# A change to a kernel

A Trainium2 kernel in raw Bass. Each change is traced through the code before it is run; then its result is given, and at the end why.

## The inputs

From the reference program:

~~~python
kernel_name = 'mk_gnn_ffn_d1_gnn_r32_93b463'
~~~

The reference program's inputs, by name, type and shape:

~~~text
x: float32 [3125, 256]
src: int32 [50000]
dst: int32 [50000]
edge_attr_18: float32 [50000, 18]
L0_gnn_Wqkv: float32 [256, 512]
L0_gnn_bqkv: float32 [512]
L0_gnn_Wk_rpe: float32 [18, 128]
L0_gnn_bk_rpe: float32 [128]
L0_gnn_Wq_rpe: float32 [18, 128]
L0_gnn_bq_rpe: float32 [128]
L0_ffn_gamma: float32 [256]
L0_ffn_beta: float32 [256]
L0_ffn_Wr: float32 [256, 8]
L0_ffn_br: float32 [8]
L0_ffn_W1: float32 [8, 256, 512]
L0_ffn_b1: float32 [8, 512]
L0_ffn_W2: float32 [8, 512, 256]
L0_ffn_b2: float32 [8, 256]
~~~

## The kernel

This version passes the check below. Parts that the changes do not touch are left out, as marked.

~~~python
from contextlib import ExitStack
import concourse.bass as bass
from concourse import mybir
P = 128
ALU = mybir.AluOpType
ACT = mybir.ActivationFunctionType
F32 = mybir.dt.float32
BF16 = mybir.dt.bfloat16
I32 = mybir.dt.int32
U32 = mybir.dt.uint32
AX_X = mybir.AxisListType.X
LOW = -1.0e30
LN_EPS = 1e-5
DEN_EPS = 1e-16
def ge(engine, sem, count):
    if isinstance(count, int) and count <= 0:
        return
    engine.wait_ge(sem, count)
# ... lines 19 to 25 left out
def gnn_ffn(nc, x, src, dst, edge_attr, Wqkv, bqkv, Wk_rpe, bk_rpe, Wq_rpe, bq_rpe,
            gamma, beta, Wr, br, W1, b1, W2, b2, out):
    N, DIM = x.shape
    E, NA = edge_attr.shape
    DH = Wk_rpe.shape[1]
    D = 8
    H = DH // D
# ... lines 33 to 35 left out
    KW = PARTS * DH // 2
    KV = KW + DIM
    KD = DIM // P
    NX, _, HID = W1.shape
    MH = HID // P
    NB = -(-N // P)
    TAIL = N - (NB - 1) * P
    SHIFT = 7
    EP = 125
    EC = E // EP
    TB = 8
    NBATCH = EC // TB
    assert EP * EC == E and NBATCH * TB == EC and NBATCH == 2 * NB
    G = 4
# ... lines 50 to 55 left out
    F_T, F_S, F_B, F_EA = 0, 1, 2, 3
    AUG = NA + 1
    STK = 6 * AUG
    RW = F_EA + STK // 2
    LEAD = G
    DVA = DV + 1
    AW = H * DVA
# ... lines 63 to 65 left out
    CB = 5
# ... lines 67 to 81 left out
    with ExitStack() as ctx:
        where = [ctx]
        def sb(name, shape, dt=F32):
            return where[0].enter_context(nc.sbuf_tensor(name, shape, dt))
        def sem(name):
            return ctx.enter_context(nc.semaphore(name))
        bank = [ctx.enter_context(nc.psum_tensor(f"bank{n}", [P, 512], F32)) for n in range(8)]
        ident = sb("ident", [P, P])
        identb = sb("identb", [P, P], BF16)
# ... lines 91 to 107 left out
        s_i = sb("s_i", [EP, EC], I32)
        t_i = sb("t_i", [EP, EC], I32)
        s_f = sb("s_f", [EP, EC])
        b_f = sb("b_f", [EP, EC])
        ea_raw = sb("ea_raw", [EP, EC * NA])
        hiA = sb("hiA", [EP, EC, NB], BF16)
        loB = [sb(f"loB{n}", [EP, TB, P], BF16) for n in range(2)]
        loBT = [sb(f"loBT{n}", [P, TB, P]) for n in range(2)]
        cnt = [sb(f"cnt{n}", [P, TB, NB]) for n in range(2)]
        picked = sb("picked", [EP, TB, NB])
        same = sb("same", [EP, TB, EP], BF16)
        within = sb("within", [EP, TB])
        prior = sb("prior", [EP, TB])
        pos = [sb(f"pos{n}", [EP, TB], I32) for n in range(2)]
        recb = [sb(f"recb{n}", [EP, TB, RW]) for n in range(2)]
# ... lines 123 to 130 left out
        gid = sb("gid", [1, NG])
        gle = sb("gle", [1, NG, NB], BF16)
        gblk = sb("gblk", [1, NG])
        Wqkv_s = sb("Wqkv_s", [P, KD, 2 * DH + DIM])
        bias = sb("bias", [P, 2 * DH + DIM])
        wraw = sb("wraw", [STK, 2 * DH])
        wpart = [sb(f"wpart{n}", [STK, 2 * DH], BF16) for n in range(PARTS)]
        wres = sb("wres", [STK, 2 * DH])
        wmask = sb("wmask", [STK, 4])
        wsum = [sb(f"wsum{n}", [STK, 2 * DH]) for n in range(2)]
        eres = [sb(f"eres{n}", [EP, TB, NA]) for n in range(2)]
        qk32 = sb("qk32", [P, 2 * DH])
        qkres = sb("qkres", [P, 2 * DH])
        qkp = sb("qkp", [P, PARTS, 2 * DH], BF16)
# ... lines 145 to 151 stand in the diff
        xsq = sb("xsq", [P, NB])
        sort.close()
        where[0] = ctx
        W1s = sb("W1s", [P, KD, NX * HID])
        attn = ExitStack()
        where[0] = attn
        rec = [sb(f"rec{n}", [P, G, RW]) for n in range(RING)]
        before = [sb(f"before{n}", [P, 1]) for n in range(RING)]
        kv = [sb(f"kv{n}", [P, G, KV]) for n in range(RING)]
        oh = [sb(f"oh{n}", [P, G, P], BF16) for n in range(2)]
        oh32 = [sb(f"ohw{n}", [P, G, P]) for n in range(RING)]
        new = [sb(f"new{n}", [P, G]) for n in range(2)]
        newr = [sb(f"newr{n}", [P, G, H]) for n in range(2)]
        ohT = [sb(f"ohT{n}", [P, GS], BF16) for n in range(2)]
# ... lines 166 to 222 left out
        tiles_f = sb("tiles_f", [P, NX])
        tzero = sb("tzero", [P, NX])
        tincl = sb("tincl", [P, NX])
        tbase = sb("tbase", [P, NX])
        tle = sb("tle", [BR, NT, NX])
        texp = sb("texp", [BR, NT])
        routing.close()
        where[0] = ffn
        xt = [sb(f"xt{n}", [P, DIM]) for n in range(TR)]
        xtT = [sb(f"xtT{n}", [P, KD, P]) for n in range(TR)]
        hid = [sb(f"hid{n}", [P, HID]) for n in range(TR)]
        hidT = [sb(f"hidT{n}", [P, HID]) for n in range(TR)]
        yt = [sb(f"yt{n}", [P, DIM]) for n in range(TR)]
# ... lines 236 to 242 stand in the diff
            wstk recb_const e1_ready e2_ready eres_ready e3_ready lead_done qk_chain qkp1 qkp2 qkp3 qtab_ready
            qk_done ke_ready prod_done c_ready ct_done fw_ready sm_ready dlt_ready dbuf_ready smt_done diff_ready dT_ready
            f_done fac_ready w_exp w_ready seg_done acc_scaled acc_done init_ready
            ex_w ex_small hb_raw rowc hb_chain hbst_ready prep prep_act norm_ready hnT_done xnT_ready logit_done router router_ready
            route route_pe route_act slot_ready filled zrows_ready sent0 xt_ready0 xt_ready1 xt_ready2 tx_done xt_copied sel_ready
            h_done gelu_done th_done hT_copied y_done y_copied stored0 stored1 stored2
            yg_ready0 yg_ready1 yg_ready2 yg_ready3 yg_ready4 combined out_done""".split()
        S = {}
        for n in names:
            if n not in S:
                S[n] = sem(n)
        ROUTE = 34
        PREP, HALF = 6 * CB + 7, 2 * CB + 5
# ... lines 256 to 280 left out
        def after_sort(engine):
            engine.wait_ge(S["scat0"], 8 * TB * NBATCH)
            engine.wait_ge(S["scat1"], 8 * TB * NBATCH)
            engine.wait_ge(S["kv_stored"], 32 * NB)
# ... lines 285 to 288 left out
        def _(sp):
            sp.dma_start(s_i[:, :], src.rearrange("(p c) -> p c", c=EC)).then_inc(S["in_src"], 16)
            sp.dma_start(t_i[:, :], dst.rearrange("(p c) -> p c", c=EC)).then_inc(S["in_ea"], 16)
# ... lines 292 to 296 left out
            sp.dma_start(ea_raw[:, :], edge_attr.rearrange("(p c) a -> p (c a)", c=EC)).then_inc(S["in_ea"], 16)
# ... lines 298 to 303 left out
            sp.wait_ge(S["pad_ready"], 4)
            for f in range(NSLOT // P // PADG):
                sp.dma_start(rec_fill[f], padrec[:, :, :].rearrange("p j r -> p (j r)")).then_inc(S["pad_done"], 16)
            sp.dma_start(rec_dram[NSLOT:NSLOT + LEAD, :], padrec[0:LEAD, 0, :]).then_inc(S["pad_done"], 16)
            with sp.Fori(0, NB - 1) as t:
                sp.wait_ge(S["qkp3"], t + 1)
                sp.dma_start(kv_dram[bass.ds(t * P, P), KW:KV], kvrow[:, :]).then_inc(S["kv_stored"], 16)
                sp.dma_start(kv_dram[bass.ds(t * P, P), 0:KW].bitcast(BF16).rearrange("n (a c) -> n a c", c=DH),
                             qkp[:, :, DH:2 * DH]).then_inc(S["kv_stored"], 16)
            sp.wait_ge(S["qkp3"], NB)
            sp.dma_start(kv_dram[(NB - 1) * P:N, KW:KV], kvrow[0:TAIL, :]).then_inc(S["kv_stored"], 16)
            sp.dma_start(kv_dram[(NB - 1) * P:N, 0:KW].bitcast(BF16).rearrange("n (a c) -> n a c", c=DH),
                         qkp[0:TAIL, :, DH:2 * DH]).then_inc(S["kv_stored"], 16)
            after_sort(sp)
            def load_ahead():
# ... lines 319 to 321 left out
                sp.dma_start(routed_dram.rearrange("(t p) d -> p t d", p=P), zrows[:, None, :].to_broadcast([P, NT, DIM]))\
                    .then_inc(S["filled"], 16)
            def load_records(g, k, i):
# ... lines 325 to 328 left out
                for tile, source, a, b in ((rec[k][:, :, :].rearrange("p j r -> p (j r)"), rec_groups, 0, G * RW),
                                           (before[k][:, :], rec_before, B_S, B_S + 1)):
                    one = source[g][:, a:b] if isinstance(g, int) else source[bass.ds(g, 1)].rearrange("g p r -> (g p) r")[:, a:b]
                    sp.dma_start(tile, one, allow_slow_non_contiguous=True).then_inc(S[f"rec_ready{k}"], 16)
                if isinstance(g, int) and g == RING - 1:
# ... lines 334 to 348 left out
            def load_tile(t, k, i):
                ge(sp, S["tx_done"], t - TR + 1)
                sp.dma_start(xt[k][:, :], routed_dram[bass.ds(t * P, P), :]).then_inc(S[f"xt_ready{k}"], 16)
            def store_tile(t, k):
                sp.wait_ge(S["y_copied"], t + 1)
                sp.dma_start(results_dram[bass.ds(t * P, P), :], yt[k][:, :]).then_inc(S[f"stored{k}"], 16)
            def load_store(t, k, i):
                load_tile(t, k, i)
                if not isinstance(t, int) or t >= TR:
# ... lines 358 to 370 left out
        def _(pool):
# ... lines 372 to 376 left out
            nc.gpsimd.memset(ident[:, :], 0.0).then_inc(S["consts"], 1)
# ... lines 378 to 383 left out
            nc.gpsimd.affine_select(out=ident[:, :], in_=ident[:, :], compare_op=ALU.not_equal, fill=1.0, base=0,
# ... lines 385 to 390 left out
            nc.gpsimd.memset(padrec[:, :, :], 0.0).then_inc(S["pad_ready"], 1)
            pool.wait_ge(S["pad_ready"], 1)
            nc.gpsimd.memset(padrec[:, :, F_S:F_B + 1], -1.0).then_inc(S["pad_ready"], 3)
# ... lines 394 to 404 left out
            pool.wait_ge(S["pad_done"], 16 * (NSLOT // P // PADG + 1))
            def scatter(i, k):
                if isinstance(i, int):
# ... lines 408 to 418 left out
            def gather(g, k, i):
                if isinstance(g, int):
# ... lines 421 to 455 left out
        def _(dve):
# ... lines 457 to 462 left out
            V.memset(zrow[:, :], 0.0).then_inc(S["init_ready"], 1)
            dve.wait_ge(S["in_src"], 16)
            V.tensor_copy(s_f[:, :], s_i[:, :]).then_inc(S["chain"], 1)
            V.tensor_scalar(pos[0][:, :], s_i[:, 0:TB], 0, None, ALU.logical_shift_right).then_inc(S["chain"], 1)
            dve.wait_ge(S["chain"], 2)
            V.tensor_scalar(loBT[0][0:EP, 0:4, 0:100].bitcast(I32), s_i[:, :].rearrange("p (a b) -> p a b", a=4), P - 1, None,
                            ALU.bitwise_and).then_inc(S["chain"], 1)
            V.tensor_scalar(loBT[1][0:EP, 0:4, 0:100].bitcast(I32), s_i[:, :].rearrange("p (a b) -> p a b", a=4), SHIFT, None,
                            ALU.logical_shift_right).then_inc(S["chain"], 1)
            dve.wait_ge(S["chain"], 4)
            V.tensor_copy(b_f[:, :].rearrange("p (a b) -> p a b", a=4), loBT[0][0:EP, 0:4, 0:100].bitcast(I32)).then_inc(S["chain"], 1)
            dve.wait_ge(S["consts"], 9)
            V.tensor_copy(identb[:, :], ident[:, :]).then_inc(S["identb_ready"], 1)
# ... lines 476 to 481 stand in the diff
                V.tensor_tensor(hiA[:, a * w:(a + 1) * w, :], iota[0:EP, None, 0:NB].to_broadcast([EP, w, NB]),
                                loBT[0][0:EP, 4 + a, 0:100, None].to_broadcast([EP, w, NB]), ALU.is_equal).then_inc(S["a_ready"], 1)
            def onehot(i, k):
                first = i * TB
                cols = b_f[:, first:first + TB] if isinstance(i, int) else b_f[:, bass.ds(first, TB)]
                return V.tensor_tensor(loB[k][:, :, :], iota[0:EP, None, :].to_broadcast([EP, TB, P]),
                                       cols.unsqueeze(2).to_broadcast([EP, TB, P]), ALU.is_equal)
            def pass1(i, k):
                ge(dve, S["hist"], i - 1)
                onehot(i, k).then_inc(S["onehot"], 1)
            batches(dve, pass1)
            dve.wait_ge(S["hist"], NBATCH)
            V.tensor_copy(tot[:, :], bank[7][:, 0:NB]).then_inc(S["tot_sb"], 1)
            dve.wait_ge(S["base_mm"], 1)
            V.tensor_scalar(bsum[:, :], bank[7][:, 64:64 + NB], float(GS - 1), None, ALU.add).then_inc(S["chain"], 1)
            dve.wait_ge(S["chain"], 7)
            V.tensor_copy(ngrp_i[:, :], bsum[:, :]).then_inc(S["chain"], 1)
            dve.wait_ge(S["chain"], 8)
            V.tensor_scalar(ngrp_i[:, :], ngrp_i[:, :], GSHIFT, None, ALU.logical_shift_right).then_inc(S["chain"], 1)
            dve.wait_ge(S["chain"], 9)
            V.tensor_copy(ngrp[:, :], ngrp_i[:, :]).then_inc(S["chain"], 1)
            dve.wait_ge(S["chain"], 10)
            V.tensor_tensor_scan(incl[:, :], ngrp[:, :], zrow[:, :], 0.0, ALU.add, ALU.add).then_inc(S["chain"], 1)
            dve.wait_ge(S["chain"], 11)
            V.tensor_tensor(excl[:, :], incl[:, :], ngrp[:, :], ALU.subtract).then_inc(S["chain"], 1)
# ... lines 507 to 511 left out
            V.tensor_tensor(gle[:, :, :], incl[0:1, None, :].to_broadcast([1, NG, NB]), gid[:, :, None].to_broadcast([1, NG, NB]), ALU.is_le).then_inc(S["chain"], 1)
            dve.wait_ge(S["chain"], 13)
            V.tensor_reduce(gblk[:, :], gle[:, :, :], AX_X, ALU.add).then_inc(S["chain"], 1)
            dve.wait_ge(S["chain"], 14)
            V.tensor_scalar(blk_i[:, :], gblk[:, :], float(NB - 1), None, ALU.min).then_inc(S["blk_ready"], 1)
            dve.wait_ge(S["moments"], 2 * NB + 1)
            V.tensor_scalar(std[:, :], xsq[:, :], 1.0 / DIM, LN_EPS, ALU.mult, ALU.add).then_inc(S["lnchain"], 1)
            dve.wait_ge(S["lnchain"], 2)
            V.reciprocal(rstd[:, :], std[:, :]).then_inc(S["lnchain"], 1)
            dve.wait_ge(S["in_w"], 32)
            V.tensor_scalar(bias[:, 0:DH], bias[:, 0:DH], SCALE, None, ALU.mult).then_inc(S["lnchain"], 1)
            V.tensor_scalar(Wqkv_s[:, :, 0:DH], Wqkv_s[:, :, 0:DH], SCALE, None, ALU.mult).then_inc(S["lnchain"], 1)
            dve.wait_ge(S["lnchain"], 5)
            def normalize(t):
                ge(dve, S["xT_done"], t)
                V.tensor_scalar(xl[:, :], xs[:, bass.ds(t, 1), :].rearrange("p a d -> p (a d)"),
                                negmean[:, bass.ds(t, 1)], rstd[:, bass.ds(t, 1)],
                                ALU.add, ALU.mult).then_inc(S["normed"], 1)
            def projected(t):
                dve.wait_ge(S["qkv_done"], t + 1)
                ge(dve, S["kv_stored"], 32 * t)
                V.tensor_tensor(kvrow[:, :], bank[7][:, 2 * DH:2 * DH + DIM], bias[:, 2 * DH:2 * DH + DIM], ALU.add)
                V.tensor_tensor(qk32[:, :], bank[7][:, 0:2 * DH], bias[:, 0:2 * DH], ALU.add).then_inc(S["table_ready"], 1)
            def second_rest(t):
                dve.wait_ge(S["qkp1"], t + 1)
                V.tensor_tensor(qkres[:, :], qk32[:, :], qkp[:, 0, :], ALU.subtract).then_inc(S["qk_chain"], 1)
            def third_rest(t):
                dve.wait_ge(S["qkp2"], t + 1)
                V.tensor_tensor(qkp[:, 2, :], qkres[:, :], qkp[:, 1, :], ALU.subtract).then_inc(S["qkp3"], 1)
            def lo_onehot(i, k):
                ge(dve, S["loB_used"], i - 1)
                onehot(i, k).then_inc(S["loB_ready"], 1)
            def counts(i, k):
                dve.wait_ge(S["loB_used"], i + 1)
                ge(dve, S["lk_done"], i)
                for j in range(TB):
                    nxt = cnt[k][:, j + 1, :] if j + 1 < TB else cnt[1 - k][:, 0, :]
                    V.tensor_tensor(nxt, cnt[k][:, j, :], bank[k][:, j * NB:(j + 1) * NB], ALU.add).then_inc(S["cnt_ready"], 1)
                    dve.wait_ge(S["cnt_ready"], i * TB + (j + 1))
            def after_first_part(i, k):
                raw = ea_raw[:, bass.ds(i * (TB * NA), TB * NA)].rearrange("p (j a) -> p j a", a=NA)
                parts = recb[k][:, :, F_EA:RW].bitcast(BF16).rearrange("p j (b a) -> p j b a", a=AUG)
                dve.wait_ge(S["e1_ready"], i + 1)
                V.tensor_tensor(eres[k][:, :, :], raw, parts[:, :, 0, 0:NA], ALU.subtract).then_inc(S["eres_ready"], 1)
            def third_part(i, k):
                parts = recb[k][:, :, F_EA:RW].bitcast(BF16).rearrange("p j (b a) -> p j b a", a=AUG)
                dve.wait_ge(S["e2_ready"], i + 1)
                V.tensor_tensor(parts[:, :, 2, 0:NA], eres[k][:, :, :], parts[:, :, 1, 0:NA], ALU.subtract)\
                    .then_inc(S["e3_ready"], 1)
            def slots(i, k):
                dve.wait_ge(S["sbc_done"], i + 1)
                for j in range(TB):
                    col = s_f[:, i * TB + j:i * TB + j + 1] if isinstance(i, int) else s_f[:, bass.ds(i * TB + j, 1)]
                    V.scalar_tensor_tensor(same[:, j, :], bank[4 + j // 4][0:EP, (j % 4) * P:(j % 4) * P + EP], col,
                                           lower[0:EP, 0:EP], ALU.is_equal, ALU.mult,
                                           accum_out=within[:, j:j + 1]).then_inc(S["within_ready"], 1)
                dve.wait_ge(S["lk_done"], i + 1)
                V.tensor_tensor(picked[:, :, :], bank[6][0:EP, 0:TB * NB].rearrange("p (j a) -> p j a", a=NB),
                                hiA[:, bass.ds(i * TB, TB), :], ALU.mult).then_inc(S["pos_chain"], 1)
                dve.wait_ge(S["pos_chain"], 2 * i + 1)
                V.tensor_reduce(prior[:, :], picked[:, :, :], AX_X, ALU.add).then_inc(S["pos_chain"], 1)
                dve.wait_ge(S["pos_chain"], 2 * i + 2)
                dve.wait_ge(S["within_ready"], TB * (i + 1))
                ge(dve, S[f"scat{k}"], (i - k) * (8 * TB))
# ... lines 576 to 599 stand in the diff
            pair(NB - 1)
            dve.wait_ge(S["in_small"], 64 * (STK // AUG))
            dve.wait_ge(S["recb_const"], 9)
            for n in range(PARTS):
                left = wraw if n == 0 else wres
                V.tensor_copy(wpart[n][:, :], left[:, :]).then_inc(S["wstk"], 1)
                dve.wait_ge(S["wstk"], 2 * n + 1)
                V.tensor_tensor(wres[:, :], left[:, :], wpart[n][:, :], ALU.subtract).then_inc(S["wstk"], 1)
                dve.wait_ge(S["wstk"], 2 * n + 2)
            V.tensor_scalar(wmask[:, 2:3], wmask[:, 0:1], -1.0, 1.0, ALU.mult, ALU.add).then_inc(S["wstk"], 1)
            V.tensor_tensor(wmask[:, 3:4], wmask[:, 0:1], wmask[:, 1:2], ALU.subtract).then_inc(S["wstk"], 1)
            dve.wait_ge(S["wstk"], 2 * PARTS + 2)
            V.tensor_scalar(wsum[0][:, :], wpart[0][:, :], wmask[:, 2:3], None, ALU.mult).then_inc(S["wstk"], 1)
            dve.wait_ge(S["wstk"], 2 * PARTS + 3)
# ... lines 614 to 621 left out
            def onehots(g, k, i):
# ... lines 623 to 632 left out
                V.tensor_scalar(newr[k % 2][:, :, :], new[k % 2][:, :, None].to_broadcast([P, G, H]), LOW, None, ALU.mult)\
# ... lines 634 to 643 left out
            def maxima(g, k):
                dve.wait_ge(S["pen_ready"], g + 1)
                dve.wait_ge(S["ct_done"], g + 1)
                first = isinstance(g, int) and g == 0
# ... lines 648 to 655 left out
                if not first:
                    V.tensor_tensor(dlt[:, :], before_it, segm[:, 0:1], ALU.subtract).then_inc(S["dlt_ready"], 1)
# ... lines 658 to 660 left out
            def shifts(g, k):
                dve.wait_ge(S["smt_done"], g + 1)
                V.tensor_tensor(diff[k][:, :, :].rearrange("p j h -> p (j h)"), cc[k % 2][:, :, :].rearrange("p j h -> p (j h)"),
                                bank[6][:, 0:G * H], ALU.subtract).then_inc(S["diff_ready"], 1)
                V.tensor_copy(dT[k][:, :], bank[6][:, G * H:G * H + H]).then_inc(S["dT_ready"], 1)
            def weighted(g, k):
                dve.wait_ge(S["w_exp"], g + 1)
                V.tensor_tensor(wv[k % 2][:, :, :, 0:DV],
                                kv[k][:, :, KW:KV].rearrange("p j (h d) -> p j h d", d=DV),
                                wv[k % 2][:, :, :, DV:DVA].to_broadcast([P, G, H, DV]), ALU.mult).then_inc(S["w_ready"], 1)
            def accumulate(g, k):
                here = dve.value_load(blk_i[0:1, bass.ds(g, 1)], min_val=0, max_val=NB - 1)
                mine = acc[:, bass.ds(here * AW, AW)]
                dve.wait_ge(S["fac_ready"], g + 1)
                ge(dve, S["acc_done"], g)
                V.tensor_tensor(mine.rearrange("p (h d) -> p h d", d=DVA), mine.rearrange("p (h d) -> p h d", d=DVA),
                                fac[k][:, :, None].to_broadcast([P, H, DVA]), ALU.mult).then_inc(S["acc_scaled"], 1)
# ... lines 678 to 683 left out
            def step(g, k, i):
                inner = not isinstance(g, int)
# ... lines 686 to 698 left out
            def stepper(sem, turn, c, each):
# ... lines 700 to 703 left out
                def settle():
                    if isinstance(c, int):
# ... lines 706 to 710 left out
            def norms(c):
                did, settle, n = stepper(S["prep"], prep_turn, c, PREP)
                heads = acc[:, bass.ds(c * (CB * AW), CB * AW)].rearrange("p (q d) -> p q d", d=DVA)
                xc = xs[:, bass.ds(c * CB, CB), :].rearrange("p q d -> p (q d)")
                def block_of(table, q):
                    return table[:, bass.ds(c * CB + q, 1), :].rearrange("p a d -> p (a d)")
                def moments(table):
# ... lines 718 to 728 left out
                did(V.tensor_tensor(att[:, :].rearrange("p (q d) -> p q d", d=DV), heads[:, :, 0:DV],
                                    den[:, :, None].to_broadcast([P, CB * H, DV]), ALU.mult))
# ... lines 731 to 733 left out
                moments(xs)
# ... lines 735 to 738 left out
                for q in range(CB):
                    did(V.tensor_scalar(block_of(hn, q), block_of(xs, q), cmv[:, q, 0:1], crstd[:, q:q + 1], ALU.subtract, ALU.mult))
                settle()
                moments(hn)
# ... lines 743 to 745 left out
                for q in range(CB):
                    ins = V.tensor_scalar(block_of(hn, q), block_of(hn, q), cmv[:, q, 0:1], crstd[:, q:q + 1], ALU.subtract, ALU.mult)
# ... lines 748 to 751 left out
            def router(c):
                did, settle, n = stepper(S["router"], router_turn, c, 2 * CB + 3)
                dve.wait_ge(S["logit_done"], c + 1)
                did(V.tensor_tensor(lg[:, :, :], bank[5][:, 0:CB * NX].rearrange("p (q e) -> p q e", e=NX),
                                    br_s[:, None, :].to_broadcast([P, CB, NX]), ALU.add))
# ... lines 757 to 763 left out
                did(V.tensor_copy(tops[:, bass.ds(c * CB, CB), :], top[:, :, 0:TOP]))
                did(V.tensor_copy(topf[:, bass.ds(c * (CB * TOP), CB * TOP)].rearrange("p (q n) -> p q n", n=TOP), topi[:, :, 0:TOP]))
# ... lines 766 to 777 left out
            route(V.tensor_tensor(hit[:, :, :], topf[:, None, :].to_broadcast([P, NX, NC]),
                                  iota[:, 0:NX, None].to_broadcast([P, NX, NC]), ALU.is_equal))
            route(V.tensor_tensor(e1[:, :], tops[:, :, 1], tops[:, :, 0], ALU.subtract))
# ... lines 781 to 788 left out
            route(V.tensor_tensor(tbase[:, :], tincl[:, :], tiles_f[:, :], ALU.subtract))
            route(V.tensor_tensor(place[:, :, :].rearrange("p e c -> p (e c)"), upto[:, :, :].rearrange("p e c -> p (e c)"),
                                  bank[6][:, 0:NX * NC], ALU.subtract))
            route(V.tensor_tensor(place2[:, :, :].rearrange("p e c -> p (e c)"), place[:, :, :].rearrange("p e c -> p (e c)"),
                                  bank[7][:, 0:NX * NC], ALU.add))
            route(V.scalar_tensor_tensor(place[:, :, :], tbase[:, :, None].to_broadcast([P, NX, NC]), float(P), place2[:, :, :],
# ... lines 795 to 798 left out
            route(V.tensor_tensor(tle[:, :, :], tincl[0:BR, None, :].to_broadcast([BR, NT, NX]),
                                  iota[0:BR, 0:NT, None].to_broadcast([BR, NT, NX]), ALU.is_le))
# ... lines 801 to 809 left out
            for n in range(PARTS):
                route(V.tensor_copy(hbpart[n][:, :], left[:, :]))
                if n + 1 < PARTS:
                    route(V.tensor_tensor(hbres[n][:, :], left[:, :], hbpart[n][:, :], ALU.subtract))
                    left = hbres[n]
            route(V.tensor_tensor(rowm[:, 3:4], rowm[:, 0:1], rowm[:, 1:2], ALU.subtract))
# ... lines 816 to 824 left out
            def choose(t, k):
                ge(dve, S["y_done"], t - TR + 1)
                V.tensor_copy(selw[k][:, :], sel[:, bass.ds(t, 1)].to_broadcast([BR, P])).then_inc(S["sel_ready"], 1)
# ... lines 828 to 836 left out
            def results(t, k, i):
                copy_hidden(t, k)
                if not isinstance(t, int) or t + 1 < NT:
# ... lines 840 to 842 left out
            with dve.Fori(0, NCH) as c:
                for k in range(CB):
                    b = c * CB + k
                    xb = xs[:, bass.ds(b, 1), :].rearrange("p a d -> p (a d)")
                    dve.wait_ge(S[f"yg_ready{k}"], 16 * TOP * (c + 1))
                    V.scalar_tensor_tensor(xb, yg[k][:, 0, :], w0[:, bass.ds(b, 1)], xb, ALU.mult, ALU.add).then_inc(S["combined"], 1)
                    dve.wait_ge(S["combined"], TOP * b + 1)
                    V.scalar_tensor_tensor(xb, yg[k][:, 1, :], w1[:, bass.ds(b, 1)], xb, ALU.mult, ALU.add).then_inc(S["combined"], 1)
        @block.scalar
        def _(act):
            A = nc.scalar
            act.wait_ge(S["in_x"], 32)
            with act.Fori(0, NB) as t:
                A.activation(off[:, :], xs[:, bass.ds(t, 1), :].rearrange("p a d -> p (a d)"), ACT.Copy,
                             accum_out=xsum[:, bass.ds(t, 1)]).then_inc(S["moments"], 1)
                act.wait_ge(S["moments"], t + 1)
            A.activation(negmean[:, :], xsum[:, :], ACT.Copy, scale=-1.0 / DIM).then_inc(S["moments"], 1)
            act.wait_ge(S["moments"], NB + 1)
            with act.Fori(0, NB) as t:
                A.activation(off[:, :], xs[:, bass.ds(t, 1), :].rearrange("p a d -> p (a d)"), ACT.Square,
                             bias=negmean[:, bass.ds(t, 1)], accum_out=xsq[:, bass.ds(t, 1)]).then_inc(S["moments"], 1)
                act.wait_ge(S["moments"], t + NB + 2)
            act.wait_ge(S["lnchain"], 1)
            A.activation(std[:, :], std[:, :], ACT.Sqrt).then_inc(S["lnchain"], 1)
            def copy_xT(t):
                act.wait_ge(S["xT_done"], t + 1)
                ge(act, S["qkv_done"], t)
                A.activation(xlT[:, :], bank[3][:, 0:DIM], ACT.Copy).then_inc(S["xT_copied"], 1)
            def first_part(t):
                act.wait_ge(S["table_ready"], t + 1)
                ge(act, S["kv_stored"], 32 * t)
                A.activation(qkp[:, 0, :], qk32[:, :], ACT.Copy).then_inc(S["qkp1"], 1)
            def second_part(t):
                act.wait_ge(S["qk_chain"], t + 1)
                A.activation(qkp[:, 1, :], qkres[:, :], ACT.Copy).then_inc(S["qkp2"], 1)
            def keep_queries(t):
                act.wait_ge(S["qkp3"], t + 1)
                A.activation(q_tab[:, bass.ds(t, 1), :, :].rearrange("p t a c -> p (t a) c"), qkp[:, :, 0:DH], ACT.Copy)\
                    .then_inc(S["qtab_ready"], 1)
            act.wait_ge(S["in_ea"], 32)
# ... lines 883 to 894 stand in the diff
                A.activation(recb[k][:, :, F_B:F_B + 1].rearrange("p j r -> p (j r)"), b_f[:, bass.ds(i * TB, TB)], ACT.Copy)
                raw = ea_raw[:, bass.ds(i * (TB * NA), TB * NA)].rearrange("p (j a) -> p j a", a=NA)
                parts = recb[k][:, :, F_EA:RW].bitcast(BF16).rearrange("p j (b a) -> p j b a", a=AUG)
                for b in (0, 3, 5):
                    ins = A.activation(parts[:, :, b, 0:NA], raw, ACT.Copy)
                ins.then_inc(S["e1_ready"], 1)
# ... lines 901 to 919 stand in the diff
                A.activation(ohT[k % 2][:, :], bank[0][:, :].bitcast(BF16)[:, 0:GS], ACT.Copy).then_inc(S["oht_copied"], 1)
                act.wait_ge(S["tr_ea"], g + 1)
                A.activation(eaT[k % 2][:, :], bank[1][0:STK, :].bitcast(BF16)[:, 0:GS], ACT.Copy).then_inc(S["eat_copied"], 1)
                act.wait_ge(S["tr_s"], g + 1)
                ge(act, S["sm_ready"], g - RING + 1)
                A.activation(pen[k][:, 0:GS], bank[2][0:H, :], ACT.Copy).then_inc(S["pen_ready"], 1)
                ge(act, S["seg_done"], g - RING + 1)
                A.activation(oh32[k][:, :, :], oh[k % 2][:, :, :], ACT.Copy).then_inc(S["oh32_ready"], 1)
            def keys(g, k):
                act.wait_ge(S["qk_done"], g + 1)
                ge(act, S["prod_done"], 2 * g)
                for a in range(2):
                    ins = A.activation(ke[:, 2 * a:2 * a + 2, :],
                                       bank[3 + a][:, :].rearrange("p (j c) -> p j c", c=2 * DH)[:, :, DH:2 * DH], ACT.Copy)
                ins.then_inc(S["ke_ready"], 1)
            def exps(g, k):
                act.wait_ge(S["diff_ready"], g + 1)
                ge(act, S["seg_done"], g - 1)
                A.activation(wv[k % 2][:, :, :, DV], diff[k][:, :, :], ACT.Exp).then_inc(S["w_exp"], 1)
            def factor(g, k):
                act.wait_ge(S["f_done"], g + 1)
                A.activation(fac[k][:, :], bank[6][:, 0:H], ACT.Exp).then_inc(S["fac_ready"], 1)
# ... lines 942 to 947 left out
            def step(g, k, i):
                inner = not isinstance(g, int)
# ... lines 950 to 957 left out
            def roots(c):
                for n in range(2):
                    act.wait_ge(S["prep"], c * PREP + (HALF if n == 0 else PREP - CB))
                    A.activation(cstd[:, :], cstd[:, :], ACT.Sqrt).then_inc(S["prep_act"], 1)
            def normed_turned(c):
                act.wait_ge(S["hnT_done"], c + 1)
                ge(act, S["logit_done"], c)
                for k in range(KD):
                    A.activation(xnT[:, k, 0:4 * P], bank[k][:, :], ACT.Identity, scale=gamT[:, k:k + 1], bias=betT[:, k:k + 1])
                    ins = A.activation(xnT[:, k, 4 * P:CB * P], bank[2][:, k * P:(k + 1) * P], ACT.Identity,
# ... lines 968 to 975 left out
            A.activation(e1[:, :], e1[:, :], ACT.Exp).then_inc(S["route_act"], 1)
            def copy_tile(t, k):
                act.wait_ge(S["tx_done"], t + 1)
                ge(act, S["h_done"], t - TR + 1)
                for a in range(KD):
                    ins = A.activation(xtT[k][:, a, :], bank[0][:, a * P:(a + 1) * P], ACT.Identity,
                                       scale=gamT[:, a:a + 1], bias=betT[:, a:a + 1])
                ins.then_inc(S["xt_copied"], 1)
            def gelu(t, k):
                act.wait_ge(S["h_done"], t + 1)
                ge(act, S["th_done"], t - TR + 1)
                A.activation(hid[k][:, :], bank[1 + k][:, :], ACT.Gelu).then_inc(S["gelu_done"], 1)
# ... lines 988 to 990 left out
            def activate(t, k, i):
                inner = not isinstance(t, int)
# ... lines 993 to 998 left out
        def _(pe):
            T = nc.tensor
# ... lines 1001 to 1003 left out
            def histogram(i, k):
                pe.wait_ge(S["onehot"], i + 1)
                for j in range(TB):
                    mm = T.matmul(bank[7][:, 0:NB], loB[k][:, j, :],
                                  hiA[:, bass.ds(i * TB + j, 1), :].rearrange("p a n -> p (a n)"),
                                  start=(isinstance(i, int) and i == 0 and j == 0),
                                  stop=(isinstance(i, int) and i == NBATCH - 1 and j == TB - 1), skip_group_check=True)
                mm.then_inc(S["hist"], 1)
# ... lines 1012 to 1014 left out
            T.matmul(bank[7][:, 64:64 + NB], ones[:, :], tot[:, :], start=True, stop=True, skip_group_check=True)
            T.matmul(bank[7][:, 128:128 + NB], upper[:, :], tot[:, :], start=True, stop=True,
                     skip_group_check=True).then_inc(S["base_mm"], 1)
            pe.wait_ge(S["in_w"], 32)
            def turn_x(t):
                pe.wait_ge(S["normed"], t + 1)
                ge(pe, S["xT_copied"], t)
                for a in range(KD):
                    mm = T.transpose(bank[3][:, a * P:(a + 1) * P], xl[:, a * P:(a + 1) * P], ident[:, :])
                mm.then_inc(S["xT_done"], 1)
            def project(t):
                pe.wait_ge(S["xT_copied"], t + 1)
                ge(pe, S["table_ready"], t)
                for a in range(KD):
                    mm = T.matmul(bank[7][:, :], xlT[:, a * P:(a + 1) * P], Wqkv_s[:, a, :],
                                  start=(a == 0), stop=(a == KD - 1))
                mm.then_inc(S["qkv_done"], 1)
            pe.wait_ge(S["identb_ready"], 2)
            pe.wait_ge(S["base_ready"], 2)
            def tile_counts(i, k):
                pe.wait_ge(S["loB_ready"], i + 1)
                ge(pe, S["cnt_ready"], (i - 1) * TB)
                ge(pe, S["loBT_ready"], i)
                for j in range(TB):
                    T.matmul(bank[k][:, j * NB:(j + 1) * NB], loB[k][:, j, :],
                             hiA[:, bass.ds(i * TB + j, 1), :].rearrange("p a n -> p (a n)"),
                             start=True, stop=True, skip_group_check=True)
                for j in range(TB):
                    mm = T.transpose(bank[2][:, :].bitcast(BF16)[:, j * P:j * P + EP], loB[k][:, j, :], identb[0:EP, 0:EP])
# ... lines 1044 to 1054 stand in the diff
                pe.wait_ge(S["cnt_ready"], (i + 1) * TB)
                ge(pe, S["pos_chain"], 2 * i)
                for j in range(TB):
                    mm = T.matmul(bank[6][0:EP, j * NB:(j + 1) * NB], loBT[k][:, j, 0:EP], cnt[k][:, j, :],
                                  start=True, stop=True, skip_group_check=True)
# ... lines 1060 to 1075 stand in the diff
            pair(0)
            with pe.Fori(1, NB - 1) as i:
                pair(i)
            pair(NB - 1)
            after_sort(pe)
            pe.wait_ge(S["wstk"], 2 * PARTS + 5)
            pe.wait_ge(S["blk_ready"], 1)
            pe.wait_ge(S["qtab_ready"], NB)
            def turn_edges(g, k, i):
                pe.wait_ge(S["oh_ready"], g + 1)
                ge(pe, S["oht_copied"], g)
                for j in range(G):
                    mm = T.transpose(bank[0][:, :].bitcast(BF16)[:, j * P:(j + 1) * P], oh[k % 2][:, j, :], identb[:, :])
                mm.then_inc(S["tr_oh"], 1)
                pe.wait_ge(S[f"rec_ready{k}"], 32 * i + 32)
                ge(pe, S["eat_copied"], g)
                for j in range(G):
                    mm = T.transpose(bank[1][0:STK, :].bitcast(BF16)[:, j * P:(j + 1) * P], rec[k][:, j, F_EA:RW].bitcast(BF16),
                                     identb[:, :])
                mm.then_inc(S["tr_ea"], 1)
                pe.wait_ge(S["newr_ready"], g + 1)
                ge(pe, S["pen_ready"], g)
                for j in range(G):
                    mm = T.transpose(bank[2][0:H, j::G], newr[k % 2][:, j, :], ident[:, :])
                mm.then_inc(S["tr_s"], 1)
            def queries_keys(g, k, i):
                here = pe.value_load(blk_i[0:1, bass.ds(g, 1)], min_val=0, max_val=NB - 1)
# ... lines 1103 to 1106 left out
                for j in range(G):
                    o = bank[3 + j // 2][:, (j % 2) * 2 * DH:(j % 2 + 1) * 2 * DH]
                    T.matmul(o, eaT[k % 2][:, j * P:(j + 1) * P], Wrpe[:, :], start=True, stop=False, skip_group_check=True)
                    for a in range(PARTS):
                        T.matmul(o[:, 0:DH], ohT[k % 2][:, j * P:(j + 1) * P],
                                 q_tab[:, bass.ds(here, 1), a, :].rearrange("p b c -> p (b c)"), start=False, stop=False,
                                 skip_group_check=True)
                    for a in range(PARTS):
                        mm = T.matmul(o[:, DH:2 * DH], identb[:, :], kv[k][:, j, 0:KW].bitcast(BF16)[:, a * DH:(a + 1) * DH],
                                      start=False, stop=(a == PARTS - 1), skip_group_check=True)
                mm.then_inc(S["qk_done"], 1)
            def turn_scores(g, k):
                pe.wait_ge(S["c_ready"], g + 1)
                ge(pe, S["fw_ready"], g)
                for j in range(G):
                    mm = T.transpose(bank[5][0:H, j::G], cc[k % 2][:, j, :], ident[:, :])
                mm.then_inc(S["ct_done"], 1)
            def turn_maxima(g, k):
                if isinstance(g, int):
# ... lines 1126 to 1130 left out
                for j in range(G):
                    T.transpose(bank[6][:, j * H:(j + 1) * H], segm[:, j::G], ident[0:H, 0:H])
                T.transpose(bank[6][:, G * H:(G + 1) * H], dbuf[:, :], ident[0:H, 0:H]).then_inc(S["smt_done"], 1)
            def growth(g, k):
                pe.wait_ge(S["dT_ready"], g + 1)
                pe.wait_ge(S["oh32_ready"], g + 1)
                T.matmul(bank[6][:, 0:H], oh32[k][:, 0, :], dT[k][:, :], start=True, stop=True,
                         skip_group_check=True).then_inc(S["f_done"], 1)
            def segment_sums(g, k):
                pe.wait_ge(S["w_ready"], g + 1)
                ge(pe, S["acc_done"], g)
                for j in range(G):
                    mm = T.matmul(bank[7][:, 0:AW], oh32[k][:, j, :], wv[k % 2][:, j, :, :].rearrange("p h d -> p (h d)"),
                                  start=(j == 0), stop=(j == G - 1))
                mm.then_inc(S["seg_done"], 1)
# ... lines 1146 to 1151 left out
            def step(g, k, i):
                inner = not isinstance(g, int)
# ... lines 1154 to 1167 left out
            def turn_normed(c):
                pe.wait_ge(S["norm_ready"], c + 1)
                ge(pe, S["xnT_ready"], c)
                for k in range(KD):
                    for q in range(CB):
                        o = bank[k][:, q * P:(q + 1) * P] if q < 4 else bank[2][:, k * P:(k + 1) * P]
                        mm = T.transpose(o, hn[:, c * CB + q, k * P:(k + 1) * P], ident[:, :])
                mm.then_inc(S["hnT_done"], 1)
            def logits(c):
                pe.wait_ge(S["xnT_ready"], c + 1)
                ge(pe, S["router"], (c - 1) * (2 * CB + 3) + 1)
                for q in range(CB):
                    for k in range(KD):
                        mm = T.matmul(bank[5][:, q * NX:(q + 1) * NX], xnT[:, k, q * P:(q + 1) * P], Wr_s[:, k, :],
                                      start=(k == 0), stop=(k == KD - 1), skip_group_check=True)
                mm.then_inc(S["logit_done"], 1)
# ... lines 1184 to 1187 left out
            T.matmul(bank[6][:, 0:NX * NC], ones[:, :], hit[:, :, :].rearrange("p e c -> p (e c)"), start=True, stop=True)
            T.matmul(bank[7][:, 0:NX * NC], upper[:, :], hit[:, :, :].rearrange("p e c -> p (e c)"), start=True, stop=True)\
# ... lines 1190 to 1192 left out
            def turn_tile(t, k, i):
                pe.wait_ge(S[f"xt_ready{k}"], 16 * i + 16)
                ge(pe, S["xt_copied"], t)
                for a in range(KD):
                    mm = T.transpose(bank[0][:, a * P:(a + 1) * P], xt[k][:, a * P:(a + 1) * P], ident[:, :])
                mm.then_inc(S["tx_done"], 1)
            def expert_of(t):
                return pe.value_load(texp_i[0:1, bass.ds(t, 1)], min_val=0, max_val=NX - 1)
            def hidden(t, k):
# ... lines 1202 to 1205 left out
                T.matmul(bank[1 + k][:, :], selw[k][:, :], hbst[:, 0:HID], start=True, stop=False)
                for a in range(KD):
                    mm = T.matmul(bank[1 + k][:, :], xtT[k][:, a, :], W1s[:, a, bass.ds(ex * HID, HID)],
                                  start=False, stop=(a == KD - 1))
                mm.then_inc(S["h_done"], 1)
            def turn_hidden(t, k):
                pe.wait_ge(S["gelu_done"], t + 1)
                ge(pe, S["hT_copied"], t)
                for m in range(MH):
                    mm = T.transpose(bank[4][:, m * P:(m + 1) * P], hid[k][:, m * P:(m + 1) * P], ident[:, :])
                mm.then_inc(S["th_done"], 1)
            def output(t, k):
# ... lines 1218 to 1220 left out
                T.matmul(bank[5 + k][:, 0:DIM], selw[k][:, :], hbst[:, HID:HB], start=True, stop=False)
                for m in range(MH):
                    mm = T.matmul(bank[5 + k][:, 0:DIM], hidT[k][:, m * P:(m + 1) * P], W2s[:, m, bass.ds(ex * DIM, DIM)],
                                  start=False, stop=(m == MH - 1))
                mm.then_inc(S["y_done"], 1)
# ... lines 1226 to 1228 left out
            def multiply(t, k, i):
                inner = not isinstance(t, int)
# ... lines 1231 to 1256 left out
~~~

## The check

Each version is built for the chip and then run in the instruction-level simulator with its race detector on. The run must end, and the outputs must be finite and agree with the reference within bounds. A version can fail by a data race, a semaphore race, a deadlock, NaN or inf, wrong values, a read of memory that it has not written, or a refusal by the build. The simulator fills memory that was never written with NaN and refuses most reads of bytes that still belong to an earlier tile.

## Change 1, to the kernel above

~~~diff
--- before.py
+++ after.py
@@ -145,7 +145,7 @@
         xl = sb("xl", [P, DIM])
         xlT = sb("xlT", [P, DIM])
         kvrow = sb("kvrow", [P, DIM])
-        srcs = [sb(f"srcs{n}", [EP, TB]) for n in range(2)]
+        srcb = sb("srcb", [EP, EC, 2], BF16)
         off = sb("off", [P, DIM])
         xsum = sb("xsum", [P, NB])
         negmean = sb("negmean", [P, NB])
@@ -236,7 +236,7 @@
         yg = [sb(f"yg{n}", [P, TOP, DIM]) for n in range(CB)]
         ffn.close()
         names = """in_src in_x in_ea in_w in_small consts identb_ready a_ready onehot hist totals tot_sb base_mm chain base_ready blk_ready
-            pad_ready pad_done lnchain normed xT_done xT_copied qkv_done table_ready kv_stored src_ready moments
+            pad_ready pad_done lnchain normed xT_done xT_copied qkv_done table_ready kv_stored moments
             loB_ready loB_used sbc_done loBT_ready cnt_chain cnt_ready lk_done within_ready within_ready pos_chain pos_ready recb_ready
             scat0 scat1
             rec_ready0 rec_ready1 rec_ready2 rec_ready3 kv_ready0 kv_ready1 kv_ready2 kv_ready3 oh_ready new_ready newr_ready tr_oh tr_ea tr_s oh32_ready oht_copied eat_copied pen_ready
@@ -476,6 +476,8 @@
             V.tensor_copy(iotab[:, :], iota[:, :]).then_inc(S["identb_ready"], 1)
             a_cols = loBT[0][0:EP, 4:8, 0:100]
             V.tensor_copy(a_cols, loBT[1][0:EP, 0:4, 0:100].bitcast(I32)).then_inc(S["chain"], 1)
+            V.tensor_copy(srcb[:, :, 0], b_f[:, :])
+            V.tensor_tensor(srcb[:, :, 1], s_f[:, :], b_f[:, :], ALU.subtract)
             dve.wait_ge(S["chain"], 6)
             for a in range(4):
                 w = EC // 4
@@ -576,24 +578,26 @@
                 V.tensor_tensor(pos[k][:, :], prior[:, :], within[:, :], ALU.add).then_inc(S["pos_ready"], 1)
             def pair(i):
                 more = not isinstance(i, int) or i + 1 < NB
+                after_first_part(2 * i, 0)
                 lo_onehot(2 * i + 1, 1)
-                counts(2 * i, 0)
+                third_part(2 * i, 0)
+                slots(2 * i, 0)
+                counts(2 * i + 1, 1)
                 projected(i)
-                slots(2 * i, 0)
-                after_first_part(2 * i, 0)
-                third_part(2 * i, 0)
-                second_rest(i)
+                after_first_part(2 * i + 1, 1)
                 if more:
                     lo_onehot(2 * i + 2, 0)
-                counts(2 * i + 1, 1)
+                third_part(2 * i + 1, 1)
+                second_rest(i)
+                slots(2 * i + 1, 1)
+                if more:
+                    counts(2 * i + 2, 0)
+                third_rest(i)
                 if more:
                     normalize(i + 1)
-                slots(2 * i + 1, 1)
-                after_first_part(2 * i + 1, 1)
-                third_part(2 * i + 1, 1)
-                third_rest(i)
             normalize(0)
             lo_onehot(0, 0)
+            counts(0, 0)
             pair(0)
             with dve.Fori(1, NB - 1) as i:
                 pair(i)
@@ -883,12 +887,6 @@
             act.wait_ge(S["recb_const"], 9)
             act.wait_ge(S["chain"], 6)
             def batch(i, k):
-                ge(act, S["sbc_done"], i - 1)
-                A.activation(srcs[k][:, :], s_f[:, bass.ds(i * TB, TB)], ACT.Copy).then_inc(S["src_ready"], 1)
-                act.wait_ge(S["loB_used"], i + 1)
-                ge(act, S["lk_done"], i - 1)
-                A.activation(loBT[k][:, :, 0:EP], bank[2][:, :].bitcast(BF16).rearrange("p (j e) -> p j e", e=P)[:, :, 0:EP],
-                             ACT.Copy).then_inc(S["loBT_ready"], 1)
                 ge(act, S[f"scat{k}"], (i - k) * (8 * TB))
                 A.activation(recb[k][:, :, F_T:F_T + 1].rearrange("p j r -> p (j r)").bitcast(I32), t_i[:, bass.ds(i * TB, TB)], ACT.Copy)
                 A.activation(recb[k][:, :, F_S:F_S + 1].rearrange("p j r -> p (j r)"), s_f[:, bass.ds(i * TB, TB)], ACT.Copy)
@@ -901,19 +899,28 @@
                 act.wait_ge(S["eres_ready"], i + 1)
                 A.activation(parts[:, :, 1, 0:NA], eres[k][:, :, :], ACT.Copy).then_inc(S["e2_ready"], 1)
                 A.activation(parts[:, :, 4, 0:NA], eres[k][:, :, :], ACT.Copy).then_inc(S["recb_ready"], 1)
+            def turned_places(i, k):
+                act.wait_ge(S["loB_used"], i + 1)
+                ge(act, S["lk_done"], i - 1)
+                A.activation(loBT[k][:, :, 0:EP], bank[2][:, :].bitcast(BF16).rearrange("p (j e) -> p j e", e=P)[:, :, 0:EP],
+                             ACT.Copy).then_inc(S["loBT_ready"], 1)
             def pair(i):
                 batch(2 * i, 0)
+                if not isinstance(i, int) or i:
+                    keep_queries(i - 1)
+                copy_xT(i)
+                turned_places(2 * i + 1, 1)
                 first_part(i)
                 batch(2 * i + 1, 1)
+                if not isinstance(i, int) or i + 1 < NB:
+                    turned_places(2 * i + 2, 0)
                 second_part(i)
-                if not isinstance(i, int) or i + 1 < NB:
-                    copy_xT(i + 1)
-                keep_queries(i)
-            copy_xT(0)
+            turned_places(0, 0)
             pair(0)
             with act.Fori(1, NB - 1) as i:
                 pair(i)
             pair(NB - 1)
+            keep_queries(NB - 1)
             def turned(g, k):
                 act.wait_ge(S["tr_oh"], g + 1)
                 ge(act, S["qk_done"], g - 1)
@@ -1044,11 +1051,11 @@
                 mm.then_inc(S["loB_used"], 1)
             def spread_sources(i, k):
                 ge(pe, S["within_ready"], i * TB)
-                pe.wait_ge(S["src_ready"], i + 1)
                 for j in range(TB):
-                    mm = T.matmul(bank[4 + j // 4][0:EP, (j % 4) * P:(j % 4) * P + EP],
-                                  srcs[k][:, j:j + 1].to_broadcast([EP, EP]), ident[0:EP, 0:EP],
-                                  start=True, stop=True, skip_group_check=True)
+                    for n in range(2):
+                        mm = T.matmul(bank[4 + j // 4][0:EP, (j % 4) * P:(j % 4) * P + EP],
+                                      srcb[:, bass.ds(i * TB + j, 1), n].to_broadcast([EP, EP]), identb[0:EP, 0:EP],
+                                      start=(n == 0), stop=(n == 1), skip_group_check=True)
                 mm.then_inc(S["sbc_done"], 1)
             def look_up(i, k):
                 pe.wait_ge(S["loBT_ready"], i + 1)
@@ -1060,16 +1067,15 @@
                 mm.then_inc(S["lk_done"], 1)
             def pair(i):
                 more = not isinstance(i, int) or i + 1 < NB
+                look_up(2 * i, 0)
                 tile_counts(2 * i + 1, 1)
                 project(i)
-                look_up(2 * i, 0)
                 spread_sources(2 * i + 1, 1)
+                look_up(2 * i + 1, 1)
                 if more:
                     tile_counts(2 * i + 2, 0)
-                look_up(2 * i + 1, 1)
-                if more:
+                    spread_sources(2 * i + 2, 0)
                     turn_x(i + 1)
-                    spread_sources(2 * i + 2, 0)
             turn_x(0)
             tile_counts(0, 0)
             spread_sources(0, 0)
~~~

### Trace

1. Hunks in order.
 - `srcs` (two fp32 [EP, TB] tiles) becomes `srcb` [EP, EC, 2] bf16.
 - Semaphore `src_ready` leaves the name list.
 - DVE gains two writes of `srcb`, reading `b_f` and `s_f`, just before `dve.wait_ge(S["chain"], 6)`.
 - DVE `pair` is reordered; `counts` runs one batch ahead, with `counts(0, 0)` first.
 - ACT `batch` loses the `srcs` copy and the `loBT` copy; the latter becomes `turned_places`.
 - ACT `pair` is reordered; `keep_queries` runs one trip late, with a final call.
 - PE `spread_sources` does two bf16 matmuls per j into banks 4 and 5, without the `src_ready` wait.
 - PE `pair` is reordered.

2. Sizes. The slices `a=4` by 100 give EC = 400, so NBATCH = 50 and NB = 25. `srcb` takes 400*2*2 = 1600 bytes per partition against 64 before. Growth is about 1.5 KiB; the total cannot be formed because allocations are left out.

3. Values. `b_f` is `s & 127`, below 128, and `s_f - b_f` is 128 times at most 24. Both are exact in bf16. With n = 0 `start`, n = 1 adding, the fp32 PSUM sum is the source number. Each j finishes its two matmuls before the next j's `start`, so clearing the bank's bits loses no open partial. The operands are both bf16 in SBUF, with partition dim EP; the stationary one has a free step of zero, as the old one had. Legal.

4. Who writes `srcb` before the first PE read? `spread_sources(0, 0)` follows `tile_counts(0, 0)`, which waits `loB_ready` 1. That increment is on a DVE one-hot issued after both `srcb` writes. The Trainium skill gives VectorE a strict FIFO queue, so the later one-hot's completion covers them. The printed `kvrow` store relies on the same arrangement through `qk32`. PE is served.

5. The inputs of the two new DVE instructions. Is `s_f` complete? It is `chain` 1, and `dve.wait_ge(S["chain"], 2)` precedes. Is `b_f` complete? Its writer is `V.tensor_copy(b_f[:, :]..., loBT[0]...).then_inc(S["chain"], 1)`, the fifth `chain` increment. The last `chain` wait before it is 4. After it come `dve.wait_ge(S["consts"], 9)` (constants, not DVE's copy), the `identb`, `iotab` and `a_cols` copies, then
 `V.tensor_copy(srcb[:, :, 0], b_f[:, :])` and
 `V.tensor_tensor(srcb[:, :, 1], s_f[:, :], b_f[:, :], ALU.subtract)`.
 The wait for `chain` 6, which would cover increment 5, stands after both. The earlier DVE readers, `onehot`, all come after that wait.

6. Does being on one engine order this read? The Trainium skill's Vector engine page says the drain does not make a same-engine read after write safe and calls for a semaphore; it also reports that one intervening DVE op removed the stale read when measured. Three ops intervene here, so the bytes would likely be right on silicon. But no wait expresses the order, and FIFO issue is not completion. Elsewhere this DVE stream waits on its own count before such a read: `chain` 7 to 11, `pos_chain`, `cnt_ready`, `wstk`, `combined`. So the `b_f` read is unordered for a detector that credits only waits. Remaining places follow.

7. Removed waits. `src_ready` guarded `srcs`, now gone; `srcb` is never rewritten. `sbc_done >= i - 1` guarded its reuse, also gone. Banks 4 and 5 are still guarded by `ge(pe, S["within_ready"], i * TB)`.

8. First trip for deadlock. DVE: `normalize(0)`, `lo_onehot(0)`; PE `turn_x(0)`, `tile_counts(0)` give `loB_used` 1; DVE `counts(0)` gives `cnt_ready` 8; ACT `turned_places(0)` gives `loBT_ready` 1, then `batch(0)` exchanges `e1_ready`/`eres_ready`/`e2_ready` with DVE. PE `look_up(0)` has `loBT_ready` 1 and `cnt_ready` 8. DVE `slots(0)` gets `sbc_done` 1 and `lk_done` 1. PE `tile_counts(1)` has `loB_ready` 2; `project(0)` gets `xT_copied` 1 after ACT's `batch(0)`. DVE `counts(1)` needs `loB_used` 2 and `lk_done` 1, both available. `projected(0)` lets ACT run `first_part(0)` and `batch(1)`. That lets DVE pass `after_first_part(1)` and publish `loB_ready` 3.

9. Same trip, rest. PE `spread_sources(1)` needs `within_ready` 8; `look_up(1)` needs `loBT_ready` 2, `cnt_ready` 16, `pos_chain` 2; `tile_counts(2)` needs `loB_ready` 3. All come. ACT `turned_places(2)` needs `loB_used` 3, then `second_part(0)` needs `qk_chain` 1. DVE `slots(1)` gets `lk_done` 2, `counts(2)` gets `loB_used` 3, `third_rest(0)` gets `qkp2` 1, `normalize(1)` needs `xT_done` 1. PE's `turn_x(1)` follows. No cycle appears.

10. A middle trip, i = 10. ACT `batch(20)` waits `scat0` >= 20*64 = 1280, ten batches of 128, from earlier scatters. `keep_queries(9)` needs `qkp3` 10, ended by DVE in the previous pair. `copy_xT(10)` needs `xT_done` 11, from PE's preceding `turn_x(10)`. Last trip, i = 24: `more` is false; `look_up(49)` needs `cnt_ready` 400, which `counts(49)` ends; `keep_queries(24)` gives the 25th `qtab_ready`. Counts agree.

11. Reuse under the new order. `counts(2)` writes `cnt[0][1..7]` and `cnt[1][0]`; `look_up(0)` and `look_up(1)` read them, closed by `ge(dve, S["lk_done"], i)` = 2. `counts(0)` reads the seeded `cnt[0]`: `loB_used` 1 comes from a PE that already waited `base_ready` 2. `loBT[0]` is rewritten by `turned_places(2)` after `lk_done` 1, and bank 2 by `tile_counts(2)` after `loBT_ready` 2. Bank 6 is rewritten in `look_up(1)` after `pos_chain` 2. `first_part(1)` overwrites `qkp[:, 0]` after `kv_stored` 32 and after `table_ready` 2, which DVE gives behind PE's `project(1)` and so behind ACT's `copy_xT(1)`, issued after `keep_queries(0)`; `third_rest(1)` waits `qkp2` 2, later still on ACT. These hold.

12. Weighing. The pipeline reorder balances, and the split arithmetic is exact. The one open place is the `b_f` read of step 5, on every schedule lacking a wait between the fifth `chain` increment and its two readers. The likely result is a data race on `b_f` inside DVE, met early in the run; the remaining doubt is whether the detector credits the ops in between as ordering.

Verdict before the run: it fails with a data race (chance of passing: 27 in 100).

### Result

The version failed with a data race.

~~~text
RaceCondition: Single-core race (core 0)
READ(b_f) without proper synchronization with prior op WRITE(b_f) which is DVE instruction #8, but this READ is only synchronized with DVE instructions through #7.
Prior Instruction I-1132 : DVE TensorCopy wait:S[chain]>=4 out=[dt.float32@b_f_set:[[400, 125], [1, 400]]] in=[dt.int32@loBT0_set:[[1024, 125], [128, 4], [1, 100]]]  update:S[chain]++1
Current Instruction I-1137 : DVE TensorCopy out=[dt.bfloat16@srcb_set:[[800, 125], [2, 400]]] in=[dt.float32@b_f_set:[[400, 125], [1, 400]]] 
~~~

## Why change 1 failed

Another version passed the same check. Against the failing version:

~~~diff
--- before.py
+++ after.py
@@ -476,9 +476,9 @@
             V.tensor_copy(iotab[:, :], iota[:, :]).then_inc(S["identb_ready"], 1)
             a_cols = loBT[0][0:EP, 4:8, 0:100]
             V.tensor_copy(a_cols, loBT[1][0:EP, 0:4, 0:100].bitcast(I32)).then_inc(S["chain"], 1)
+            dve.wait_ge(S["chain"], 6)
             V.tensor_copy(srcb[:, :, 0], b_f[:, :])
             V.tensor_tensor(srcb[:, :, 1], s_f[:, :], b_f[:, :], ALU.subtract)
-            dve.wait_ge(S["chain"], 6)
             for a in range(4):
                 w = EC // 4
                 V.tensor_tensor(hiA[:, a * w:(a + 1) * w, :], iota[0:EP, None, 0:NB].to_broadcast([EP, w, NB]),
~~~

The new copy `V.tensor_copy(srcb[:, :, 0], b_f[:, :])` reads `b_f` with no wait on its writer. The `chain` increments run: `s_f` 1, `pos[0]` 2, the two `loBT` ops 3 and 4, `b_f` 5, `a_cols` 6. The last `chain` wait before the read is 4, the one that the message prints on I-1132. It covers DVE through #7, while the `b_f` write, I-1132, is #8 and the reader is I-1137. `dve.wait_ge(S["consts"], 9)` does not count the `b_f` write, and the wait for 6 stood after both new readers. The `tensor_tensor` that follows reads `b_f` under the same gap, but the message names only the copy.

The rule comes from the message, which wants a same-engine read after write synchronized. A skill page likewise says the drain does not make one safe. Moving `dve.wait_ge(S["chain"], 6)` above both readers is a true cure: 6 increments include the fifth.

On a chip, likely only the checker objects: three DVE copies (`identb`, `iotab`, `a_cols`) intervene, and the Vector engine page measured that one intervening op removed the stale read in its cases. This kernel was not run on a chip.

The trace in hindsight. The forecast was right. Step 5 decided it, by counting `b_f` as the fifth `chain` increment against a last wait of 4 and a wait for 6 placed after the readers. The message agrees: the write is #8, covered only through #7. The doubt left in step 12, whether the detector credits intervening ops as ordering, is settled: it does not. The passing version keeps the reordered pipeline and the two-matmul spread, so the checks of steps 3, 4 and 7 to 11 match a version that passed in the simulator. Step 6's "likely be right on silicon" rests on the skill page's measured cases and was not run.

To carry over. When a new instruction is slipped in front of an existing wait, check that the waits above it on the same engine cover the writer of each operand; a same-engine read after write on DVE needs such a wait or an explicit drain between the two, even with other DVE ops between.
